# A change to a kernel

A Trainium2 kernel in raw Bass. Each change is traced through the code before it is run; then its result is given, and at the end why.

## The inputs

The reference program's inputs, by name, type and shape:

~~~text
x: float32 [1, 2048, 256]
ctx_768: float32 [1, 1601, 192]
mask_BxS2_bf1: bool [1, 1601]
L0_xattn_g_norm: float32 [256]
L0_xattn_null_kv: float32 [2, 64]
L0_xattn_Wq: float32 [256, 1024]
L0_xattn_Wkv: float32 [192, 2048]
L0_xattn_Wout: float32 [1024, 256]
L0_xattn_g_out: float32 [256]
L0_ffn_k0: bool [512, 1024]
L0_ffn_k1: bool [1024, 1024]
L0_ffn_k2: bool [1024, 256]
L0_ffn_s0: float32 []
L0_ffn_s1: float32 []
L0_ffn_s2: float32 []
~~~

## The kernel

This version passes the check below. Parts that the changes do not touch are left out, as marked.

~~~python
from contextlib import ExitStack
import concourse.bass as bass
from concourse import mybir
F32 = mybir.dt.float32
F32R = mybir.dt.float32r
U8 = mybir.dt.uint8
ALU = mybir.AluOpType
ACT = mybir.ActivationFunctionType
AX = mybir.AxisListType
P = 128
SEQ, DIM = 2048, 256
CTX, CDIM = 1601, 192
HEADS, HD = 16, 64
INNER = HEADS * HD
PAIRS = HEADS // 2
QT = SEQ // P
QB, QW = 4, 512
DC = DIM // P
KEYS = CTX + 1
KT = (KEYS + P - 1) // P
KPAD = KT * P
NULL_TILE, NULL_ROW = CTX // P, CTX % P
CAUG = CDIM + 2
C1 = CAUG - P
KCH = KPAD // 4
# ... lines 26 to 28 left out
MXJ = 4 * MXF + 1
QH = QT // 2
SW = QW // 2
FF = 1024
FK = FF // P
EPS = 1e-5
SCALE = float(HD) ** -0.5
# ... lines 36 to 40 left out
BY_VECTOR = {QB * PAIRS - 1: (5, 6, 7, 8)}
BY_TENSOR = {b: (12,) for b in range(QB * PAIRS - QB, QB * PAIRS - 1)} | {QB * PAIRS - 1: (11, 12)}
assert STEPS % 2 == 0 and (STEPS - RING // 2) % RING == 0
# ... lines 44 to 50 stand in the diff
REST_AT = {0: 9, 1: 12, 2: 9, 3: 8}
W1_AT = {17: (0, 1, 2), 18: (3, 4, 5), 21: (6,), 22: (7,)}
W0_AT = {17: (0, 1), 18: (2, 3)}
ONE_SUM = QB * PAIRS - 2
ALL_BY_VECTOR = CYCLES * (PAIRS - 1) + 18
def maxima_jobs(dn, qb, plain=False):
    at = MXJ - 1 if plain else REST_AT[qb]
    order = list(range(at)) + [MXJ - 1] + list(range(at, MXJ - 1))
    return [(dn, qb, i, k) for k, i in enumerate(order)]
def plan_pair(first, last):
    plan = [{"pre": [], "post": [], "C": [], "spare": []} for _ in range(CYCLES)]
# ... lines 62 to 78 left out
    for c in range(CYCLES):
        jobs = []
        if not last:
            jobs += [("K", 1, i) for i in range(4) if K_AT[i] == c] + [("Q", 1, i) for i in range(4) if Q_AT[i] == c]
# ... lines 83 to 87 left out
        for job in jobs:
            assert c not in (0, 7, 13, 20)
            plan[c]["spare"].append((y, job))
            y += 1
        if last and c in C_AT:
            assert x >= len(stream)
# ... lines 94 to 98 left out
PLAN_LAST, X_LAST, Y_LAST, _ = plan_pair(False, True)
assert X_FIRST == X_PAIR and THIRD_FIRST == THIRD_PAIR
def plan_head():
# ... lines 102 to 108 stand in the diff
        order += queries(c)
    for job in maxima_jobs(0, 0, True):
        order += [("SA",) + job, next(values)]
    for job in maxima_jobs(0, 1)[:HEAD_SA]:
        order += [("SA",) + job, next(values)]
        if job[3] == 0:
            order += [("MX", 0)]
# ... lines 116 to 122 stand in the diff
            x += 1
        else:
            out.append((y, job))
# ... lines 126 to 135 left out
def sums_of(b):
    return [kt for kt in range(KT) if kt not in BY_VECTOR.get(b, ()) + BY_TENSOR.get(b, ())]
def adds_of(b):
    tiles = sums_of(b)
    if b >= ONE_SUM:
        return [(0, tiles[0:2])] + [(0, (kt,)) for kt in tiles[2:]]
    chains = [(0, tiles[0:2]), (1, tiles[2:4])] + [(i % 2, (kt,)) for i, kt in enumerate(tiles[4:])]
# ... lines 143 to 145 left out
def freed_by(b, kt):
    return sums_until(b) + next(k for k, (_, tiles) in enumerate(adds_of(b)) if kt in tiles) + 1
def sums_job(plan, dn, qb):
    return next(y for at in plan for y, job in at["spare"] if job == ("L", dn, qb))
def seeds_until(step):
    k, odd = divmod(step, 2)
    if k < ALL_BY_VECTOR:
        return k + 1, 2 * k + 1 + odd
# ... lines 154 to 166 left out
def rows(g):
    return slice(HD * g, HD * g + HD)
def quarter(q):
    return slice(32 * q, 32 * q + 32)
def xattn_ffn_kernel(nc, x, ctx_in, mask, g_norm, null_kv, wq, wkv, wout, g_out, k0, k1, k2, s0, s1, s2, out):
    v_dram = nc.dram_tensor("v_scratch", [PAIRS, P, KT, P], F32, kind="Internal").ap()
# ... lines 173 to 176 left out
    with ExitStack() as es:
        def psum(name, shape):
            return es.enter_context(nc.psum_tensor(name, shape, F32))
        def sem(name):
            return es.enter_context(nc.semaphore(name))
        start = (nc.sbuf_base + 63) // 64 * 64
        at = {"": start}
        def sb(name, shape, dt=F32, region=""):
            size = 1
            for n in shape[1:]:
                size *= n
            size = (size * (1 if dt == U8 else 4) + 63) // 64 * 64
            t = nc.alloc_sbuf_tensor_at(name, shape, dt, offset=at[region])
            at[region] += size
            return t
# ... lines 192 to 212 left out
        wkp1 = [sb(f"wkp1_{u}", [C1, P]) for u in range(2)]
        qh, ql, kh, kl = [], [], [], []
        def operands(u):
            qh.append(sb(f"qh{u}", [P, SEQ], F32R))
            ql.append(sb(f"ql{u}", [P, SEQ], F32R))
            kh.append(sb(f"kh{u}", [P, KPAD], F32R))
            kl.append(sb(f"kl{u}", [P, KPAD], F32R))
# ... lines 220 to 223 left out
        cT0 = sb("cT0", [P, KPAD])
        cT1 = sb("cT1", [C1, KPAD])
        end_tail0 = at["tail1"] = at["head"] = at[""]
# ... lines 227 to 231 left out
        at["vp0"] = at[""]
        vp = [sb("vp0", [P, KT, P]), vp1]
        acc = [sb(f"acc{r}", [P, 2, QW]) for r in range(2)]
# ... lines 235 to 241 stand in the diff
        xs = sb("xs", [P, QT, DIM], region="head")
        mask8 = sb("mask8", [KT, P], U8, region="head")
        maskf = sb("maskf", [KT, P], region="head")
        grow = sb("grow", [DC, P], region="head")
        m13 = sb("m13", [P, KT], region="head")
        st = sb("st", [P, QT, 6], region="head")
        mv = sb("mv", [P, QT, 2], region="head")
        sd = sb("sd", [P, QT], region="head")
        rs = sb("rs", [P, QT], region="head")
        assert at["head"] <= end_head
        k0raw = sb("k0raw", [P, 2 * DC, FF], U8, region="spent")
        k1raw = sb("k1raw", [P, FK, FF], U8, region="spent")
        k2raw = sb("k2raw", [P, FK, DIM], U8, region="spent")
        gout = sb("gout", [P, DIM], region="spent")
        wo_sb = sb("wo_sb", [P, PAIRS, DIM], region="spent")
        at["sum"] = at["spent"]
        hf = [sb(f"hf{r}", [P, QW], region="spent") for r in range(2)]
        assert at["spent"] <= end_tail0, (at["spent"], end_tail0)
        xres = sb("xres", [P, QT, DIM], region="tail0")
        w0 = sb("w0", [P, DC, FF], F32R, region="tail0")
        w1 = [sb("w1_0", [P, FF], F32R, region="tail0")]
# ... lines 263 to 266 left out
        assert at["tail0"] <= end_spent, (at["tail0"], end_spent)
        at["late"] = end_all
        attn = [sb(f"attn{r}", [P, DIM], region="spent") for r in range(2)]
        assert at["spent"] <= end_tail0, (at["spent"], end_tail0)
        at["odd"] = end_all + (FK - 2) * FF * 4
        w1 += [sb(f"w1_{k}", [P, FF], F32R, region="late") for k in range(1, FK)]
# ... lines 273 to 278 stand in the diff
        ylo = sb("ylo", [P, DC, QW], F32R, region="tail1")
        h0hi = sb("h0hi", [P, FK, QW], F32R, region="tail1")
        assert at["tail1"] <= end_early
        h0lo = sb("h0lo", [P, FK, QW], F32R, region="tail1")
        assert at["tail1"] <= end_early + 3 * 2 * QW * 4
# ... lines 284 to 286 left out
        assert at["tail1"] <= end_all, (at["tail1"], end_all)
# ... lines 288 to 301 left out
        ps_v = [ps_s[1][:, g, :] for g in range(2)]
        ps_t = ps_o
        ps_f = [ps_x[:, 0, :], ps_x[:, 1, :], ps_s[1][:, 0, :]]
# ... lines 305 to 312 stand in the diff
        null_set = sem("null_set")
        maskf_made, maskT_made, m13_made, keybias_made = sem("maskf_made"), sem("maskT_made"), sem("m13_made"), sem("keybias_made")
        flag_made = sem("flag_made")
        ctx_masked = sem("ctx_masked")
        tr_made, tr_free = sem("tr_made"), sem("tr_free")
        vh_made, vh_free = sem("vh_made"), sem("vh_free")
        v_stored = [sem(f"v_stored{r}") for r in range(2)]
# ... lines 320 to 380 left out
        def pair_loop(eng, body):
            body(FIRST_PAIR, PLAN_FIRST, True, False)
            for n in range(1, PAIRS - 1):
# ... lines 384 to 389 left out
        def load_pair_weights(eng, n, u):
            c = n * P
            eng.dma_start(wqp[:, :, :], wq[:, bass.ds(c, P)].rearrange("(c p) n -> p c n", p=P)).then_inc(w_loaded[u], 16)
            eng.dma_start(wkp0[u][:, :], wkv[0:P, bass.ds(c, P)]).then_inc(w_loaded[u], 16)
            eng.dma_start(wkp1[u][0:CDIM - P, :], wkv[P:CDIM, bass.ds(c, P)]).then_inc(w_loaded[u], 16)
        @block.sync
        def _(sp):
            half = NULL_TILE // 2
            for h in range(2):
                tiles = slice(h * half, (h + 1) * half)
                sp.dma_start(ctxA[:, tiles, 0:CDIM], ctx_in[0, h * half * P:(h + 1) * half * P, :].rearrange("(t p) c -> p t c", p=P)).then_inc(ld_ctx[h], 16)
            sp.wait_ge(clear_ctx, 2)
            sp.dma_start(mask8[0:NULL_TILE, :], mask[0, 0:NULL_TILE * P].rearrange("(t p) -> t p", p=P)).then_inc(ld_mask, 16)
            sp.dma_start(mask8[NULL_TILE:KT, 0:NULL_ROW], mask[:, NULL_TILE * P:CTX]).then_inc(ld_mask, 16)
            sp.dma_start(ctxA[0:NULL_ROW, NULL_TILE, 0:CDIM], ctx_in[0, NULL_TILE * P:CTX, :]).then_inc(ld_ctx[2], 16)
# ... lines 405 to 408 left out
            sp.wait_ge(init, 4)
            row = CDIM - P
            for u in range(2):
                sp.dma_start(wkp1[u][row:row + 1, :].rearrange("a (h d) -> a h d", h=2),
# ... lines 413 to 430 stand in the diff
                sp.dma_start(m_dram[n, qb].rearrange("g (t w) -> (g t) w", w=P), rowbuf[qb % 2][:, :]).then_inc(shift_stored, 16)
            def spread_shift(n, qb):
                b = blocks(n, qb)
# ... lines 434 to 438 left out
                sp.dma_start(shift[qb % 2][:, :, :], m_dram[n, qb].unsqueeze(0).broadcast_to([P, 2, QW])).then_inc(shift_set[qb], 16)
# ... lines 440 to 442 left out
            def store_sums(n, qb):
                b = blocks(n, qb)
                sp.wait_ge(s_copied, b + 1)
                for g in range(2):
                    sp.dma_start(s_dram[n, qb, g].rearrange("(h w) -> h w", w=SW), s_sb[g * HD:g * HD + HD:32, :]).then_inc(s_stored, 16)
# ... lines 448 to 455 left out
            def spread_rec(n, qb):
                b = blocks(n, qb)
                sp.wait_ge(r_stored, 16 * (b + 1))
                for g in range(2):
                    sp.dma_start(rb[rows(g), :], r_dram[n, qb, g, :].unsqueeze(0).broadcast_to([HD, QW])).then_inc(r_loaded, 16)
# ... lines 461 to 466 stand in the diff
                    store_v(job[1] // 2)
                    stores += 1
                    if stores == 1:
                        spread_shift(0, 0)
                elif job[0] == "MX":
                    store_shift(0, 0)
# ... lines 473 to 478 stand in the diff
            def body(pair, plan, first, last):
                n, half, u = pair
                nn, nhalf, nu = after(pair)
# ... lines 482 to 488 left out
                if not last:
                    sp.dma_start(vp[nu][:, :, :], v_dram[nn]).then_inc(v_loaded[nu], 16)
# ... lines 491 to 504 left out
                if last:
                    sp.wait_ge(o_stored[0], 16 * (2 * PAIRS - 1))
# ... lines 507 to 513 left out
                if last:
                    sp.wait_ge(y0_var, 2)
                    sp.wait_ge(o_stored[1], 16 * (2 * PAIRS - 1))
# ... lines 517 to 536 left out
            for r in range(2):
                sp.wait_ge(o_stored[r], 16 * 2 * PAIRS)
# ... lines 539 to 547 left out
        def _(gp):
            gp.memset(ctxA[:, NULL_TILE, :], 0.0).then_inc(clear_ctx, 1)
# ... lines 550 to 552 left out
            gp.affine_select(out=ident[:, :], in_=ident[:, :], compare_op=ALU.not_equal, fill=1.0, base=0,
                             pattern=[[-1, P]], channel_multiplier=1).then_inc(ident_made, 1)
            gp.memset(ones[:, :], 1.0).then_inc(init, 1)
# ... lines 556 to 562 stand in the diff
            gp.memset(epscol[:, :], EPS)
            gp.memset(minus_one[:, :], -1.0)
            gp.memset(minus_half[:, :], -0.5)
            gp.memset(eps2col[:, :], EPS * EPS).then_inc(init, 1)
            gp.memset(ctxA[:, 0:NULL_TILE, CDIM + 1:CAUG], 0.0).then_inc(null_set, 1)
            gp.wait_ge(clear_ctx, 1)
            gp.affine_select(out=ctxA[:, NULL_TILE, CDIM + 1:CAUG], in_=ctxA[:, NULL_TILE, CDIM + 1:CAUG],
                             compare_op=ALU.not_equal, fill=1.0, base=-NULL_ROW, pattern=[[0, 1]],
                             channel_multiplier=1).then_inc(null_set, 1)
            gp.memset(mx[:, :, :], 0.0).then_inc(init, 1)
            def add(n, u, qb, k):
# ... lines 574 to 576 left out
                terms = [prob[:, slot(u, KT * qb + kt), :, :] for kt in tiles]
# ... lines 578 to 617 left out
            gp.sem_inc(sums_p, 1)
            gp.wait_ge(init, 6)
            pair_loop(gp, body)
            def root(i, r, n):
                gp.wait_ge(cv_made, n + 1)
                gp.tensor_tensor(cve[i % 2][:, r:r + 1], cmv[i % 2][:, r, 1:2], epscol[:, :], ALU.add).then_inc(cve_made, 1)
                gp.wait_ge(cve_made, n + 1)
                gp.tensor_tensor(crs[i % 2][:, r:r + 1], cve[i % 2][:, r:r + 1], minus_half[:, 0:1], ALU.pow).then_inc(crs_made, 1)
# ... lines 626 to 634 left out
        def _(act):
            act.sem_inc(p_made, S_BUFS)
            act.sem_inc(f_free, 3)
            def spare(c, j, job, pair):
                at = y_count(j, pair)
                ps = y_bank(c, j, pair)
                if job[0] in "KQ":
                    nxt, _, nu = after(pair)
                    act.wait_ge(y_job_made, at + 1)
                    if job[0] == "K":
                        cols = slice(job[2] * KCH, (job[2] + 1) * KCH)
                        act.activation(kh[nu][:, cols], ps[:, 0:KCH], ACT.Copy).then_inc(k_hi, 1)
                    else:
                        cols = slice(job[2] * QW, (job[2] + 1) * QW)
                        act.activation(qh[nu][:, cols], ps[:, :], ACT.Copy).then_inc(q_hi, 1)
                elif job[0] == "MX":
                    _, dn, qb = job
# ... lines 652 to 656 left out
                    act.activation(rowbuf[qb % 2][:, :], ps[0:8, 0:P], ACT.Copy, scale=-1.0).then_inc(row_made, 1)
                    act.wait_ge(row_made, b + 1)
                    act.sem_inc(y_job_free, 1)
                else:
                    _, dn, qb = job
# ... lines 662 to 665 left out
                    act.activation(s_sb[:, :], ps[:, 0:SW], ACT.Copy).then_inc(s_copied, 1)
                    act.wait_ge(s_copied, b + 1)
                    act.sem_inc(y_job_free, 1)
            def copy_o(n, qb, first):
# ... lines 670 to 673 left out
                act.activation(o_sb[qb % 2][:, :], ps_o[qb % 2][:, :], ACT.Copy).then_inc(o_copied, 1)
            def evac_v(h):
                kt, half = h // 2, h % 2
                act.wait_ge(vh_made, h + 1)
                if half == 0 and kt >= 2:
                    act.wait_ge(v_stored[kt % 2], 16 * (kt // 2))
                act.activation(vsb[kt % 2][:, half * 512:(half + 1) * 512], ps_v[h % 2],
                               ACT.Copy).then_inc(vh_free, 1)
            roots = iter(range(4))
            def root():
                c = next(roots)
# ... lines 685 to 690 stand in the diff
                if job[0] == "CT":
                    i = job[1]
                    tiles = min(2, KT - 2 * i)
                    cols = slice(2 * i * P, (2 * i + tiles) * P)
                    act.wait_ge(tr_made, i + 1)
                    act.activation(cT0[:, cols], ps_tr[i % 2][:, 0:tiles * P], ACT.Copy)
# ... lines 697 to 702 stand in the diff
                    act.wait_ge(tr_made, i + 1)
                    for c in range(DC):
                        copied = act.activation(xT[:, c, t * P:(t + 2) * P], ps_tr[i % 2][:, c * 2 * P:(c + 1) * 2 * P],
                                                ACT.Copy, scale=gcol[:, c:c + 1])
                    copied.then_inc(tr_free, 1)
# ... lines 708 to 717 stand in the diff
                if i == 0:
                    act.wait_ge(k_lo, 4 * PAIRS)
                    act.wait_ge(q_lo, QB * PAIRS)
                    act.dma_start(k1raw[:, :, :], k1.rearrange("(c p) n -> p c n", p=P)).then_inc(ld_raw, 16)
                elif i == 1:
                    act.dma_start(k0raw[:, :, :], k0.rearrange("(c p) n -> p c n", p=P)).then_inc(ld_raw, 16)
                elif i == 2:
                    act.dma_start(k2raw[:, :, :], k2.rearrange("(c p) n -> p c n", p=P)).then_inc(ld_raw, 16)
                elif i == 3:
                    act.dma_start(wo_sb[:, :, :], wout.rearrange("(c p) n -> p c n", p=P)).then_inc(ld_wo, 16)
                else:
                    act.dma_start(gout[:, :], g_out.unsqueeze(0).broadcast_to([P, DIM])).then_inc(ld_gout, 16)
            def last_sums():
                act.wait_ge(y_job_made, y_count(Y_LAST, LAST_PAIR) + 1)
                act.wait_ge(s_stored, 32 * (QB * PAIRS - 1))
                act.activation(s_sb[:, :], ps_last[:, 0:SW], ACT.Copy).then_inc(s_copied, 1)
# ... lines 734 to 738 left out
            def seed(n, c):
                if CYCLES * n + c >= ALL_BY_VECTOR:
                    return
                for s in (2 * c, 2 * c + 1):
                    qb, kt = s // KT, s % KT
                    if kt < 2:
# ... lines 745 to 752 left out
                    act.activation(ps_s[s % S_BUFS][:, heads, :], shift[qb % 2][:, heads, :], ACT.Copy).then_inc(seeded_a, 1)
            def body(pair, plan, first, last):
# ... lines 755 to 757 left out
                for c in range(CYCLES):
                    for s in (2 * c, 2 * c + 1):
                        kt = s % KT
# ... lines 761 to 770 left out
                        act.activation(prob[:, slot(u, s), :, :], ps_s[s % S_BUFS][:, :, :], ACT.Exp,
                                       bias=keybias[:, kt:kt + 1], scale=SCALE).then_inc(p_made, 1)
# ... lines 773 to 776 left out
                    if c == K_AT[0] and first:
                        for r in range(2):
                            act.wait_ge(v_stored[r], 16 * ((KT + 1 - r) // 2))
# ... lines 780 to 799 left out
                if last:
                    for h in range(2):
                        act.wait_ge(t_made, 2 * h + 2)
                        act.activation(yhi[:, :, 2 * h * P:(2 * h + 2) * P], ps_x[:, h, :].rearrange("p (c q) -> p c q", c=DC),
                                       ACT.Copy).then_inc(yhi_made, 2)
# ... lines 805 to 809 left out
            def round_y(b, t):
                act.wait_ge(t_made, turns_before(b) + t + 1)
                act.activation(yhi[:, :, t * P:(t + 1) * P], ps_t[t % 2][:, 0:DIM].rearrange("p (c q) -> p c q", c=DC),
                               ACT.Copy).then_inc(yhi_made, 1)
# ... lines 814 to 816 left out
            def relu(b, j, scale):
# ... lines 818 to 823 left out
                act.sem_inc(f_free, 1)
            def tail(b, with_next):
# ... lines 826 to 828 left out
                if start:
                    act.wait_ge(sums_p, sums_until(QB * PAIRS))
# ... lines 831 to 837 left out
                for m in range(DC):
                    j = 16 + m
                    act.wait_ge(f_made, 18 * b + j + 1)
                    act.activation(fT[m][:, :], ps_f[j % 3], ACT.Copy, scale=s2x8[:, :]).then_inc(fT_made, 1)
                    act.wait_ge(fT_made, DC * b + m + 1)
                    act.sem_inc(f_free, 1)
# ... lines 844 to 850 left out
        def _(dve):
            dve.sem_inc(c_free, 2)
            dve.sem_inc(out_stored[0], 16)
            dve.sem_inc(out_stored[1], 16)
            dve.sem_inc(t_free, 2)
            dve.sem_inc(h_free, 2)
# ... lines 857 to 862 left out
            dve.tensor_scalar(ctxA[:, :, CDIM], m13[:, :], -1.0, 1.0, ALU.mult, ALU.add).then_inc(flag_made, 1)
            dve.tensor_tensor(keybias[:, :], m13[:, :], ctxA[:, :, CDIM + 1], ALU.add).then_inc(keybias_made, 1)
# ... lines 865 to 868 left out
            for i in range(CT_N):
                if 2 * i == NULL_TILE:
                    dve.wait_ge(ld_ctx[2], 16)
                elif 2 * i % (NULL_TILE // 2) == 0:
                    dve.wait_ge(ld_ctx[4 * i // NULL_TILE], 16)
# ... lines 874 to 876 left out
            def statistics(c):
                dve.wait_ge(ld_x[c], 16)
                for t in range(4 * c, 4 * c + 4):
                    dve.bn_stats(st[:, t, :], xs[:, t, :]).then_inc(ln_stats, 1)
                dve.wait_ge(ln_stats, 4 * (c + 1))
                for t in range(4 * c, 4 * c + 4):
                    got = dve.bn_aggr(mv[:, t, :], st[:, t, :])
                got.then_inc(ln_var, 1)
            def normalise(c):
                dve.wait_ge(ln_sd, c + 1)
                dve.reciprocal(rs[:, 4 * c:4 * c + 4], sd[:, 4 * c:4 * c + 4]).then_inc(ln_rs, 1)
                dve.wait_ge(ln_rs, c + 1)
                dve.wait_ge(ln_var, c + 1)
                for t in range(4 * c, 4 * c + 4):
                    dve.tensor_scalar(xs[:, t, :], xs[:, t, :], mv[:, t, 0:1], rs[:, t:t + 1],
                                      ALU.subtract, ALU.mult).then_inc(ln_out, 1)
            def rest_of_keys(c, j, pair):
                nxt, _, nu = after(pair)
                cols = slice(c * KCH, (c + 1) * KCH)
                ps = y_bank(K_AT[c], j, pair)
                dve.wait_ge(k_hi, 4 * nxt + c + 1)
                dve.tensor_tensor(kl[nu][:, cols], ps[:, 0:KCH], kh[nu][:, cols].bitcast(F32), ALU.subtract).then_inc(k_lo, 1)
                dve.wait_ge(k_lo, 4 * nxt + c + 1)
                dve.sem_inc(y_job_free, 1)
            def rest_of_queries(c, j, pair):
                nxt, _, nu = after(pair)
                cols = slice(c * QW, (c + 1) * QW)
                ps = y_bank(Q_AT[c], j, pair)
                dve.wait_ge(q_hi, QB * nxt + c + 1)
                dve.tensor_tensor(ql[nu][:, cols], ps[:, :], qh[nu][:, cols].bitcast(F32), ALU.subtract).then_inc(q_lo, 1)
                dve.wait_ge(q_lo, QB * nxt + c + 1)
                dve.sem_inc(y_job_free, 1)
            def maxima(j, job, pair, ps, halves=None):
# ... lines 910 to 922 left out
                if k == MXJ - 1:
                    dve.wait_ge(x_free, at + 1)
                    if pair is None:
                        dve.wait_ge(init, 6)
# ... lines 927 to 933 left out
            def normalise_late(qb):
                b = blocks(PAIRS - 1, qb)
# ... lines 936 to 946 left out
            def statistics_of_block_0(i, j):
                at = x_count(j, LAST_PAIR)
                dve.wait_ge(x_made, at + 1)
                dve.wait_ge(pv_done, RING + STEPS * (PAIRS - 1))
# ... lines 951 to 954 left out
                    dve.tensor_copy(y0[:, t, :], ps_x[:, t % 2, 0:DIM]).then_inc(y0_step, 1)
                for t in range(2 * i, 2 * i + 2):
                    got = dve.bn_aggr(y0mv[0][:, t, :], y0st[:, t, :])
# ... lines 958 to 972 stand in the diff
                    maxima(j, job[1:], None, head_x(j))
            def attn_block_0(part):
                if part == 0:
# ... lines 976 to 978 left out
                    dve.tensor_tensor(y0[:, :, :], y0[:, :, :], gout[:, :].unsqueeze(1).broadcast_to([P, 4, DIM]), ALU.mult).then_inc(y0_step, 1)
                    return
                half = slice(2 * part - 2, 2 * part)
                dve.wait_ge(y0_step, 5)
                dve.tensor_tensor(xres[:, half, :], xres[:, half, :], y0[:, half, :], ALU.add).then_inc(y0_step, 1)
                dve.wait_ge(y0_step, 5 + part)
                for t in range(2 * part - 2, 2 * part):
                    dve.bn_stats(y0st[:, t, :], xres[:, t, :]).then_inc(y0_stats, 1)
                if part == 2:
# ... lines 988 to 991 left out
            def split_small_weights(q):
                if q == 0:
                    dve.wait_ge(ld_raw, 48)
                    dve.wait_ge(ld_g, 48)
                    dve.wait_ge(pv_done, RING + STEPS * (PAIRS - 1))
                    dve.tensor_scalar(s2x8[:, :], scol[:, 2:3], 8.0, None, ALU.mult).then_inc(s2_made, 1)
                cols = slice(q * DIM, (q + 1) * DIM)
                dve.tensor_tensor(w0[:, :, cols], k0raw[:, 0:DC, cols], k0raw[:, DC:2 * DC, cols], ALU.subtract).then_inc(w0_made, 1)
            def seed(n, c):
                alone = CYCLES * n + c >= ALL_BY_VECTOR
                for s in (2 * c, 2 * c + 1) if alone else (2 * c,):
                    qb, kt = s // KT, s % KT
# ... lines 1004 to 1041 left out
            def chain(b, k):
# ... lines 1043 to 1046 left out
                if k < 4:
# ... lines 1048 to 1050 left out
                    dve.sem_inc(stood, 1)
                    dve.bn_aggr(cmv[i % 2][:, 0, :], cst[i % 2][:, 0, :]).then_inc(cv_made, 1)
                if 1 <= k < 5:
                    i = k - 1
                    dve.wait_ge(crs_made, 8 * (b - 1) + ROOT[("A", i)] + 1)
                    dve.tensor_scalar(attn[i % 2][:, :], ps_c[i % 2][:, 0:DIM], cmv[i % 2][:, 0, 0:1], crs[i % 2][:, 0:1],
                                      ALU.subtract, ALU.mult).then_inc(c_free, 1)
# ... lines 1058 to 1061 left out
                    dve.sem_inc(stood, 1)
                    step(dve.bn_stats(cst[i % 2][:, 1, :], xr), ("B4", i))
                    dve.sem_inc(stood, 1)
                    dve.bn_aggr(cmv[i % 2][:, 1, :], cst[i % 2][:, 1, :]).then_inc(cv_made, 1)
                if 2 <= k < 6:
# ... lines 1067 to 1071 left out
                    dve.tensor_scalar(ysb[i % 2][:, :], xr, cmv[i % 2][:, 1, 0:1], crs[i % 2][:, 1:2],
                                      ALU.subtract, ALU.mult).then_inc(y_made, 1)
                if 4 <= k < 8:
                    rest_of_y(b, k - 4)
            def rest_of_y(b, t):
                dve.wait_ge(yhi_made, 4 * b + t + 1)
                dve.tensor_tensor(ylo[:, :, t * P:(t + 1) * P], ps_t[t % 2][:, 0:DIM].rearrange("p (c q) -> p c q", c=DC),
                                  yhi[:, :, t * P:(t + 1) * P].bitcast(F32), ALU.subtract).then_inc(y_split, 1)
                dve.wait_ge(y_split, 4 * b + t + 1)
                dve.sem_inc(t_free, 1)
            for h in range(2):
                dve.wait_ge(yhi_made, 2 * h + 2)
                dve.tensor_tensor(ylo[:, :, 2 * h * P:(2 * h + 2) * P], ps_x[:, h, :].rearrange("p (c q) -> p c q", c=DC),
                                  yhi[:, :, 2 * h * P:(2 * h + 2) * P].bitcast(F32), ALU.subtract).then_inc(y_split, 2)
            dve.wait_ge(y_split, 4)
            dve.sem_inc(t_free, 4)
            def split(b, j):
# ... lines 1089 to 1093 left out
                dve.tensor_tensor(lo[:, j % 8, :], hf[j % 2][:, :], hi[:, j % 8, :].bitcast(F32),
                                  ALU.subtract).then_inc(h_free, 1)
            def tail(b, with_next):
# ... lines 1097 to 1101 left out
                if start:
                    dve.wait_ge(sums_p, sums_until(QB * PAIRS))
# ... lines 1104 to 1114 left out
                for t in range(4):
# ... lines 1116 to 1120 left out
                    dve.sem_inc(t_free, 1)
# ... lines 1122 to 1131 left out
        def _(pe):
            pe.sem_inc(pv_done, RING)
# ... lines 1134 to 1137 left out
            pe.transpose(ps_o[1][:, 0:DC], grow[:, :], ident[0:DC, 0:DC]).then_inc(gT_made, 1)
            def project_v(h, part):
                kt, half = h // 2, h % 2
# ... lines 1141 to 1153 stand in the diff
                if k == 0:
                    pe.wait_ge(q_hi, QB * n + qb + 1)
                if k == 0 and qb == 0:
                    pe.wait_ge(k_hi, 4 * (n + 1))
                if i < MXJ - 1:
                    qt, chunk = 4 * qb + i // MXF, i % MXF
                    for g in range(2):
                        last = pe.matmul(ps[:, g, 0:MXW], qh[u][rows(g), qt * P:(qt + 1) * P],
                                         kh[u][rows(g), chunk * MXW:(chunk + 1) * MXW], start=True, stop=True)
                else:
                    for t in range(4):
                        for g in range(2):
                            last = pe.matmul(ps[:, g, t * MXR:(t + 1) * MXR], qh[u][rows(g), (4 * qb + t) * P:(4 * qb + t + 1) * P],
                                             kh[u][rows(g), MXF * MXW:KEYS], start=True, stop=True)
                last.then_inc(x_made, 1)
            def attn_out_0(i, j):
# ... lines 1170 to 1173 left out
                for t in range(2 * i, 2 * i + 2):
                    for k in range(PAIRS):
                        last = pe.matmul(ps_x[:, t % 2, 0:DIM], otb[:, k, t * P:(t + 1) * P], wo_sb[:, k, :],
                                         start=(k == 0), stop=(k == PAIRS - 1))
                last.then_inc(x_made, 1)
            def spare(c, j, job, pair, plan=None):
# ... lines 1180 to 1196 left out
                if job[0] == "K":
                    nxt, nhalf, nu = after(pair)
                    i = job[2]
                    if i == 0:
                        pe.wait_ge(w_loaded[nu], 48 * (nhalf + 1))
                        if pair is None:
                            pe.wait_ge(ld_null_k, 32)
                    cols = slice(i * KCH, (i + 1) * KCH)
# ... lines 1205 to 1209 left out
                elif job[0] == "Q":
                    i = job[2]
                    if pair is None:
                        pe.wait_ge(tr_free, CT_N + 2 * i + 2)
                    cols = slice(i * QW, (i + 1) * QW)
# ... lines 1215 to 1218 left out
                elif job[0] == "MX":
                    _, dn, qb = job
                    n = 0 if pair is None else pair[0] + dn
                    pe.wait_ge(mx_made, blocks(n, qb) + 1)
                    if pair is None:
                        pe.wait_ge(init, 6)
                    pe.matmul(ps[0:HD, 0:P], mx[:, qb % 2, :], ident[:, :], start=True, stop=True).then_inc(y_job_made, 1)
                else:
                    _, dn, qb = job
                    sums(ps, pair[0] + dn, qb)
            def sums(ps, n, qb):
                b = blocks(n, qb)
                terms = [prob[:, slot(n % 2, KT * qb + kt), :, :] for kt in BY_TENSOR.get(b, ())] + [acc[qb % 2]]
                for i, term in enumerate(terms):
                    if i == len(terms) - 1:
                        pe.wait_ge(sums_p, sums_until(b + 1))
                    for q in range(4):
                        cols = slice(q % 2 * SW, (q % 2 + 1) * SW)
                        last = pe.matmul(ps[quarter(q), 0:SW], ones[:, 0:32], term[:, q // 2, cols], start=(i == 0), stop=(i == len(terms) - 1))
                last.then_inc(y_job_made, 1)
            for n, job in HEAD:
                if job[0] == "CT":
# ... lines 1241 to 1244 left out
                    if i >= 2:
                        pe.wait_ge(tr_free, i - 1)
                    for k in range(min(2, KT - 2 * i)):
                        pe.transpose(ps_tr[i % 2][:, k * P:(k + 1) * P], ctxA[:, 2 * i + k, 0:P], ident[:, :])
                        last = pe.transpose(ps_tr[i % 2][0:C1, (2 + k) * P:(3 + k) * P], ctxA[:, 2 * i + k, P:CAUG], ident[:, :])
                    last.then_inc(tr_made, 1)
                    if i == CT_N - 1:
                        pe.wait_ge(tr_free, CT_N)
                elif job[0] == "XT":
                    t = 2 * job[1]
                    i = CT_N + job[1]
                    if t % 4 == 0:
                        pe.wait_ge(ln_out, t + 4)
                    pe.wait_ge(tr_free, i - 1)
                    for c in range(DC):
                        for k in range(2):
                            last = pe.transpose(ps_tr[i % 2][:, (2 * c + k) * P:(2 * c + k + 1) * P],
                                                xs[:, t + k, c * P:(c + 1) * P], ident[:, :])
# ... lines 1263 to 1268 stand in the diff
                    if n >= 2:
                        pe.wait_ge(x_free, n - 1)
                    maxima(n, job[1:], None, head_x(n))
# ... lines 1272 to 1274 left out
            pe.wait_ge(tr_free, CT_N + XT_N)
            def scores(n, u, s):
                qb, kt = s // KT, s % KT
                qs, ks = slice(qb * QW, (qb + 1) * QW), slice(kt * P, (kt + 1) * P)
# ... lines 1279 to 1281 left out
                for left, right in ((kh[u], qh[u]), (kl[u], qh[u]), (kh[u], ql[u])):
                    for g in range(2):
                        last = pe.matmul(ps_s[s % S_BUFS][:, g, :], left[rows(g), ks], right[rows(g), qs],
                                         start=False, stop=(right is ql[u]), skip_group_check=True)
                last.then_inc(s_made, 1)
            def values(n, u, s, plan, pair):
                qb, kt = s // KT, s % KT
                if kt == 0:
# ... lines 1290 to 1293 left out
                for g in range(2):
                    last = pe.matmul(ps_o[qb % 2][rows(g), :], vp[u][:, kt, rows(g)], prob[:, slot(u, s), g, :],
                                     start=(kt == 0), stop=(kt == KT - 1))
                last.then_inc(pv_done, 1)
            def last_sums(u):
# ... lines 1299 to 1302 left out
                for i, term in enumerate(terms):
                    for q in range(4):
                        cols = slice(q % 2 * SW, (q % 2 + 1) * SW)
# ... lines 1306 to 1395 left out
            def tail(b, with_next):
# ... lines 1397 to 1401 left out
                for m in range(8):
                    if start and m == 2:
                        pe.wait_ge(y_job_free, y_count(Y_LAST, LAST_PAIR))
                        pe.wait_ge(o_copied, QB * PAIRS)
# ... lines 1406 to 1443 left out
~~~

## The check

Each version is built for the chip and then run in the instruction-level simulator with its race detector on. The run must end, and the outputs must be finite and agree with the reference within bounds. A version can fail by a data race, a semaphore race, a deadlock, NaN or inf, wrong values, a read of memory that it has not written, or a refusal by the build. The simulator fills memory that was never written with NaN and refuses most reads of bytes that still belong to an earlier tile.

## Change 1, to the kernel above

~~~diff
--- before.py
+++ after.py
@@ -44,7 +44,9 @@
 assert MXF == 3 and 0 < MXR and MXR % 2 == 0 and 4 * MXR <= 512 and KPAD % 4 == 0
 CT_N = (KT + 1) // 2
 XT_N = QT // 2
-V_BESIDE_K = [0, 2, 2, 3]
+V_FIRST = 17
+V_CUT = 6 * P
+PARTS = {0: [("T1", 0), ("T3", 0)], 1: [("W", 0)], 2: [("W", 1)], 3: [("T1", 1), ("T3", 1)]}
 K_AT, Q_AT, MX_AT, L_AT, C_AT = (4, 5, 6, 10), (11, 14, 18, 19), (21, 3, 8, 16), (9, 15, 22, 2), (17, 18)
 RECIP_AT = (11, 17, 24, 4)
 HEAD_SA = 10
@@ -102,7 +104,8 @@
     values = iter([("V", h, part) for h in range(2 * KT) for part in range(2)])
     order = [("CT", i) for i in range(CT_N)]
     for c in range(4):
-        order += [("K", c)] + [next(values) for _ in range(V_BESIDE_K[c])]
+        order += [("P",) + part for part in PARTS[c]] + [("K", c)]
+    order += [next(values) for _ in range(V_FIRST)]
     def queries(c):
         return [("XT", 2 * c), next(values), ("XT", 2 * c + 1), next(values), ("Q", c), next(values)]
     for c in range(4):
@@ -116,7 +119,7 @@
     order += [job for job in values]
     out, x, y = [], 0, 0
     for job in order:
-        if job[0] in ("CT", "XT", "V"):
+        if job[0] in ("CT", "XT", "V", "P"):
             out.append((None, job))
         elif job[0] == "SA":
             out.append((x, job))
@@ -235,7 +238,7 @@
         end_all = at[""]
         assert end_all <= nc.sbuf_usable_end, end_all
         wv0 = sb("wv0", [P, INNER], region="head")
-        wv1 = sb("wv1", [C1, INNER], region="head")
+        wv1 = sb("wv1", [P, INNER], region="head")
         vsb = [sb(f"vsb{r}", [P, INNER], region="head") for r in range(2)]
         ctxA = sb("ctxA", [P, KT, CAUG], region="head")
         assert at["head"] <= end_early
@@ -273,6 +276,13 @@
         otb = sb("otb", [P, PAIRS, QW], region="late")
         acc_d = sb("acc_d", [P, 2, QW], region="sum")
         fT = [sb(f"fT{m}", [P, QW], region="shift") for m in range(DC)]
+        at["parts"] = end_all
+        chi0, clo0, c1 = [sb(name, [P, KPAD], F32R, region="parts") for name in ("chi0", "clo0", "c1")]
+        assert at["parts"] <= at["odd"]
+        at["parts"] = at["odd"] + FF * 4
+        whi = [sb(f"whi{r}", [P, INNER], F32R, region="parts") for r in range(2)]
+        wlo = [sb(f"wlo{r}", [P, INNER], F32R, region="parts") for r in range(2)]
+        assert at["parts"] <= at["late"]
         acc_odd = sb("acc_odd", [P, 2, QW], region="odd")
         assert at["late"] <= nc.sbuf_usable_end, (at["late"], nc.sbuf_usable_end)
         yhi = sb("yhi", [P, DC, QW], F32R, region="tail1")
@@ -305,8 +315,9 @@
         ps_last = ps_s[1][:, 1, :]
         ld_ctx = [sem(f"ld_ctx{c}") for c in range(3)]
         ld_mask, ld_x, ld_g = sem("ld_mask"), [sem(f"ld_x{c}") for c in range(4)], sem("ld_g")
-        ld_wv, ld_null_k, ld_null_v = sem("ld_wv"), sem("ld_null_k"), sem("ld_null_v")
+        ld_wv, ld_null_k = sem("ld_wv"), sem("ld_null_k")
         init = sem("init")
+        v_hi, v_lo, v_null, v_rest = sem("v_hi"), sem("v_lo"), sem("v_null"), sem("v_rest")
         ld_gn, gT_made, gcol_made = sem("ld_gn"), sem("gT_made"), sem("gcol_made")
         ident_made = sem("ident_made")
         clear_ctx = sem("clear_ctx")
@@ -413,18 +424,21 @@
                              null_kv[0:1, :].unsqueeze(1).broadcast_to([1, 2, HD])).then_inc(ld_null_k, 16)
             load_pair_weights(sp, 0, 0)
             load_x(1)
-            sp.dma_start(wv1[row + 1:row + 2, :].rearrange("a (h d) -> a h d", h=HEADS),
-                         null_kv[1:2, :].unsqueeze(1).broadcast_to([1, HEADS, HD])).then_inc(ld_null_v, 16)
             sp.dma_start(wv0[:, :], wkv[0:P, INNER:2 * INNER]).then_inc(ld_wv, 16)
-            sp.dma_start(wv1[0:CDIM - P, :], wkv[P:CDIM, INNER:2 * INNER]).then_inc(ld_wv, 16)
+            for r in range(2):
+                sp.dma_start(wv1[rows(r), :], wkv[P:CDIM, INNER:2 * INNER]).then_inc(ld_wv, 16)
             load_x(2)
             load_x(3)
             for c, s in enumerate((s0, s1, s2)):
                 sp.dma_start(scol[:, c:c + 1], s.unsqueeze(0).broadcast_to([P, 1])).then_inc(ld_g, 16)
             def store_v(kt):
                 sp.wait_ge(vh_free, 2 * (kt + 1))
-                sp.dma_start(v_dram[:, :, kt, :].rearrange("r p d -> p r d"),
-                             vsb[kt % 2][:, :].rearrange("p (r d) -> p r d", d=P)).then_inc(v_stored[kt % 2], 16)
+                keys = slice(0, NULL_ROW if kt == NULL_TILE else P)
+                sp.dma_start(v_dram[:, keys, kt, :].rearrange("r p d -> p r d"),
+                             vsb[kt % 2][keys, :].rearrange("p (r d) -> p r d", d=P)).then_inc(v_stored[kt % 2], 16)
+                if kt == NULL_TILE:
+                    sp.dma_start(v_dram[:, NULL_ROW + 1:P, kt, :].rearrange("r p d -> p r d"),
+                                 vsb[kt % 2][NULL_ROW + 1:P, :].rearrange("p (r d) -> p r d", d=P)).then_inc(v_rest, 16)
             def store_shift(n, qb):
                 b = blocks(n, qb)
                 sp.wait_ge(row_made, b + 1)
@@ -461,6 +475,9 @@
             def store_o(n, qb):
                 sp.wait_ge(norm_done, blocks(n, qb) + 1)
                 sp.dma_start(o_dram[n, :, qb * QW:(qb + 1) * QW], o_sb[qb % 2][:, :]).then_inc(o_stored[qb % 2], 16)
+            for g in range(2):
+                sp.dma_start(v_dram[:, NULL_ROW, NULL_TILE, rows(g)],
+                             null_kv[1:2, :].broadcast_to([PAIRS, HD])).then_inc(v_null, 16)
             stores = 1
             for _, job in HEAD:
                 if job[0] == "V" and job[1] % 2 and job[2]:
@@ -473,6 +490,8 @@
                     stores = 0
             for r in range(2):
                 sp.wait_ge(v_stored[r], 16 * ((KT + 1 - r) // 2))
+            sp.wait_ge(v_rest, 16)
+            sp.wait_ge(v_null, 32)
             sp.dma_start(vp[0][:, :, :], v_dram[0]).then_inc(v_loaded[0], 16)
             def load_ot(b):
                 sp.dma_start(otb[:, :, :], o_dram[:, :, bass.ds(b * QW, QW)].rearrange("k p q -> p k q")).then_inc(ot_loaded, 16)
@@ -556,7 +575,7 @@
             gp.wait_ge(init, 1)
             gp.wait_ge(ident_made, 2)
             gp.wait_ge(clear_ctx, 2)
-            gp.memset(wv1[CDIM - P:C1, :], 0.0).then_inc(init, 1)
+            gp.sem_inc(init, 1)
             for u in range(2):
                 gp.memset(wkp1[u][CDIM - P:C1, :], 0.0).then_inc(init, 1)
             gp.wait_ge(init, 4)
@@ -685,6 +704,16 @@
                 act.wait_ge(ln_var, c + 1)
                 act.activation(sd[:, 4 * c:4 * c + 4], mv[:, 4 * c:4 * c + 4, 1], ACT.Sqrt, scale=1.0 + EPS,
                                bias=eps2col[:, :]).then_inc(ln_sd, 1)
+            def high_part(what, r):
+                cols = slice(V_CUT, KPAD) if r else slice(0, V_CUT)
+                if what == "W":
+                    act.wait_ge(ld_wv, 48)
+                    act.activation(whi[r][:, :], (wv1 if r else wv0)[:, :], ACT.Copy).then_inc(v_hi, 1)
+                elif what == "T1":
+                    act.wait_ge(tr_free, CT_N)
+                    act.activation(chi0[:, cols], cT0[:, cols], ACT.Copy).then_inc(v_hi, 1)
+                else:
+                    act.activation(c1[rows(0), cols], cT1[rows(0), cols], ACT.Copy).then_inc(v_hi, 1)
             act.wait_ge(init, 5)
             act.activation(preload[:, 0:1], epscol[:, :], ACT.Sqrt)
             for n, job in HEAD:
@@ -697,6 +726,8 @@
                     act.activation(cT1[:, cols], ps_tr[i % 2][0:C1, 2 * P:(2 + tiles) * P], ACT.Copy).then_inc(tr_free, 1)
                     if i >= CT_N - 2:
                         root()
+                elif job[0] == "P":
+                    high_part(*job[1:])
                 elif job[0] == "XT":
                     t = 2 * job[1]
                     i = CT_N + job[1]
@@ -708,10 +739,10 @@
                 elif job[0] == "V":
                     if job[2]:
                         evac_v(job[1])
+                        if job[1] in (2, 4):
+                            root()
                 elif job[0] != "SA":
                     spare(0, n, ("MX", 0, 0) if job[0] == "MX" else (job[0], 0, job[1]), None)
-                    if job in (("K", 1), ("K", 2)):
-                        root()
                     if job == ("K", 3):
                         act.wait_ge(gcol_made, 1)
             def load_ffn_weights(i):
@@ -958,15 +989,29 @@
                 got.then_inc(y0_var, 1)
                 dve.wait_ge(y0_step, 2 * i + 2)
                 dve.sem_inc(x_free, 1)
+            low_parts = iter(range(1, 7))
+            def low_part(what, r):
+                dve.wait_ge(v_hi, next(low_parts))
+                cols = slice(V_CUT, KPAD) if r else slice(0, V_CUT)
+                if what == "W":
+                    dve.tensor_tensor(wlo[r][:, :], (wv1 if r else wv0)[:, :], whi[r][:, :].bitcast(F32), ALU.subtract).then_inc(v_lo, 1)
+                elif what == "T1":
+                    dve.tensor_tensor(clo0[:, cols], cT0[:, cols], chi0[:, cols].bitcast(F32), ALU.subtract).then_inc(v_lo, 1)
+                else:
+                    dve.tensor_tensor(c1[rows(1), cols], cT1[rows(0), cols], c1[rows(0), cols].bitcast(F32), ALU.subtract).then_inc(v_lo, 1)
             statistics(0)
             statistics(1)
             normalise(0)
-            normalise(1)
-            beside_k = {0: lambda: statistics(2), 1: lambda: statistics(3), 2: lambda: normalise(2), 3: lambda: normalise(3)}
             for j, job in HEAD:
                 if job[0] == "K":
                     rest_of_keys(job[1], j, None)
-                    beside_k[job[1]]()
+                    if job[1] == 3:
+                        statistics(2)
+                        statistics(3)
+                        for c in range(1, 4):
+                            normalise(c)
+                elif job[0] == "P":
+                    low_part(*job[1:])
                 elif job[0] == "Q":
                     rest_of_queries(job[1], j, None)
                 elif job[0] == "SA":
@@ -1141,13 +1186,17 @@
                 keys, cols = slice(kt * P, (kt + 1) * P), slice(half * 512, (half + 1) * 512)
                 if part == 0:
                     if h == 0:
-                        pe.wait_ge(ld_wv, 32)
-                        pe.wait_ge(ld_null_v, 16)
+                        pe.wait_ge(v_lo, 4)
+                    if h == 2 * (V_CUT // P):
+                        pe.wait_ge(v_lo, 6)
                     if h >= 2:
                         pe.wait_ge(vh_free, h - 1)
-                    pe.matmul(ps_v[h % 2], cT0[:, keys], wv0[:, cols], start=True, stop=False)
+                    pe.matmul(ps_v[h % 2], chi0[:, keys], whi[0][:, cols], start=True, stop=False)
+                    pe.matmul(ps_v[h % 2], clo0[:, keys], whi[0][:, cols], start=False, stop=False)
+                    pe.matmul(ps_v[h % 2], chi0[:, keys], wlo[0][:, cols], start=False, stop=False)
                 else:
-                    pe.matmul(ps_v[h % 2], cT1[:, keys], wv1[:, cols], start=False, stop=True).then_inc(vh_made, 1)
+                    pe.matmul(ps_v[h % 2], c1[:, keys], whi[1][:, cols], start=False, stop=False)
+                    pe.matmul(ps_v[h % 2], c1[:, keys], wlo[1][:, cols], start=False, stop=True).then_inc(vh_made, 1)
             def maxima(j, job, pair, ps):
                 dn, qb, i, k = job
                 n, _, u = pair if pair is not None and dn == 0 else after(pair)
@@ -1263,6 +1312,8 @@
                     last.then_inc(tr_made, 1)
                 elif job[0] == "V":
                     project_v(*job[1:])
+                elif job[0] == "P":
+                    continue
                 elif job[0] == "SA":
                     if n == 1:
                         pe.wait_ge(tr_free, CT_N + XT_N)
~~~

### Trace

1. Hunks in order.
- Constants: `V_BESIDE_K` goes; `V_FIRST = 17`, `V_CUT = 768` and `PARTS` arrive.
- `plan_head`: "P" jobs stand before each K, then 17 V parts; "P" is emitted with index None.
- `wv1` grows from 66 to 128 partitions.
- New region "parts": `chi0`, `clo0`, `c1`, `whi`, `wlo`.
- Semaphores `v_hi`, `v_lo`, `v_null`, `v_rest` are added; `ld_null_v` goes.
- Sync: `wv1` is loaded twice, the null value goes straight to `v_dram`, and tile 12 is stored in two pieces.
- Gpsimd: a memset becomes `sem_inc(init, 1)`.
- Scalar: `high_part`; two roots move to V jobs 2 and 4.
- Vector: `low_part`; statistics and normalisation move after K 3.
- Tensor: V is now five F32R matmuls, gated by `v_lo`.

2. Does the iterator `values` run dry? It holds 26 * 2 = 52 parts. `V_FIRST` takes 17, four `queries` take 3 each (12, total 29), and the plain maxima take MXJ = 13 (total 42). `HEAD_SA` takes 10, total 52. The last `next(values)` gives the last item exactly, and the closing list is empty. No StopIteration arises.

3. Space. KT = 13 and KPAD = 1664, so one [P, KPAD] tile takes 6656 bytes. Three take 19968, and "odd" starts at end_all + 6 * 4096 = 24576, so the first assert holds. The second start is 24576 + 4096 = 28672, and four tiles of 4096 end it at 45056. "late" holds seven `w1` tiles (28672) and `otb` (8 * 512 * 4 = 16384), which also ends at 45056. Equality satisfies `<=`. `acc_odd` covers 24576 to 28672, which the gap spares. `wv1` has unchanged bytes per partition.

4. Who overwrites "parts"? `w1_1` to `w1_5` overlap `chi0`, `clo0`, `c1`; `otb` overlaps `whi`, `wlo`. The `W1_AT` entries and the `otb` loads belong to the end. The last V matmul comes before the scores on the tensor queue, where matmuls complete in program order according to the Trainium skill's TensorE page. A late writer behind a `pv_done` value is therefore behind them. `v_stored` likewise puts the sync queue after `vh_free`, thus after every `vh_made`.

5. First writes and reads. `v_hi` order: T1 0 (1), T3 0 (2), W 0 (3), W 1 (4), T1 1 (5), T3 1 (6). `low_parts` yields 1 to 6 over the same HEAD order. `act.wait_ge(tr_free, CT_N)` stands before the first read of `cT0`, and `ld_wv` 48 is exactly three DMAs. The vector reads of `cT0`, `cT1` and `wv` inherit these through `v_hi`. The tensor engine at h = 0 waits `v_lo` 4, enough for columns 0 to 768 and both weights. Middle trip h = 12: kt = 6, columns from 768, guarded by `v_lo` 6. Last h = 25: kt = 12, columns 1536 to 1664, inside the second cut. All closed.

6. Does `c1` compute the right product? Rows 0 to 63 hold the high part, rows 64 to 127 the low part, and `wv1` carries the same 64 weight rows in both halves. So `c1` with `whi[1]` and `wlo[1]` gives all four products. The first 128 rows give hi*hi, lo*hi, hi*lo. Only lo*lo is dropped, which is small. The single start is the first matmul, the single stop the last; the output is 512 fp32, one bank.

7. Operand legality. `c1[rows(1), cols]` is written from two inputs that both start at partition 0, so the two-quadrant hang condition of the VectorE page is absent. The output starts at 64 with 64 partitions. Matmul operands are F32R on both sides, written as F32R tiles by scalar and vector; `bitcast(F32)` is used for reads.

8. Null key. CTX = 1601 gives tile 12, row 65. The old `wv1` rows 64 and 65 supplied zero and null_v. Now stores cover rows 0 to 64 and 66 to 127, and the two `v_null` DMAs cover row 65, both 64-column halves, all eight pairs. The three byte sets are disjoint. Before loading `vp[0]`, sync waits seven and six stores, `v_rest` 16 and `v_null` 32. Every later `vp` load follows on the same queue. Rows above 65 come from zeroed context, hence zero.

9. Does the extra read of `vsb[0]` by `v_rest` race with a reuse? Within the head, tile 12 is the last writer of `vsb[0]`. Afterwards the head bytes may be reused, and the scalar engine at c = 4 waits only `v_stored`, not `v_rest`. The assert `(STEPS - RING // 2) % RING == 0` with STEPS = 52 allows RING = 8 (104 slots of 4096 bytes do not fit). In cycle 4 the exponentials of steps 8 and 9 come first. Step 8 overwrites the slot of step 0, so it must follow the values of step 0, which need `vp[0]`, which sync loads after `v_rest`. The wait lines themselves are left out, but this slot reuse needs them. The order is transitive; the vector's `kl[1]` and `ql[1]` follow `k_hi` and `q_hi`, and it is `ql[1]` that lies over `vsb[0]`.

10. Removed memset: `init` reads 1 after ones, then `sem_inc` gives 2 and the two `wkp1` memsets 3 and 4. The immediate increment comes after `gp.wait_ge(init, 1)`, and init 4, the sum of all four increments, still requires both memsets. No bytes hang on the second count, since DMAs fill all of `wv1`.

11. Deadlock from moved statistics? Scalar calls root 0 and 1 at CT 5 and 6; vector runs statistics 0, 1, then normalise 0, needing only `ln_sd` 1. After K 3, vector runs statistics 2 and 3, then normalise 1 to 3, needing `ln_sd` 4. Scalar reaches roots 2 and 3 at V h = 2 and 4. Part 1 of h = 4 is index 9, within the first 17, so the tensor engine arrives without needing `ln_out`. At h = 4, scalar waits `v_stored[0]` 16, which needs only `vh_free` 2. XT 0 comes later. No cycle.

12. Sync's `stores` counter: "MX" comes after 43 values, index 42. The next stores are at indices 43, 47 and 51. The first makes `stores` 1 and calls `spread_shift(0, 0)`; it occurs. The scalar MX job depends on earlier SA jobs, among others, and not on these stores.

13. PSUM: V still uses `ps_s[1]`, with `vh_free` h - 1 before each reuse. V was already interleaved with XT and SA, so bank sharing has no new kind. Odd-step seeds come from scalar after its own last evacuation, while even ones go to the other buffer; part of the seed code is left out.

14. Weighing: no printed line yields a fault. The riskiest new access is the `v_rest` read of `vsb[0]`, closed by `sp.wait_ge(v_rest, 16)` before the `vp[0]` load and by slot reuse in cycle 4. Second is the exact-fit "parts" region. The forecast is that the version passes.

Verdict before the run: it passes the check (chance of passing: 83 in 100).

### Result

The version passed the check. It also gave the right result on a Trainium2 chip.

## Why change 1 passed

A near version deadlocked:

~~~text
DeadlockException: Deadlock detected!
simulate(): machine quiescent with 50 timeline(s) still parked — deadlock:
  core 0 I-196: parked on SemWait { wait: SyncWait { sync_type: semaphore, id: 131, ant_name: Some("vh_free"), wait_mode: sem_ge_imm, wait_value: Some(2), wait_reg: None }, receive_overhead_ns: 0 }
  core 0 I-2241: parked on SemWait { wait: SyncWait { sync_type: semaphore, id: 135, ant_name: Some("ln_var"), wait_mode: sem_ge_imm, wait_value: Some(3), wait_reg: None }, receive_overhead_ns: 8 }
[cut]
~~~

From that version to this one:

~~~diff
--- before.py
+++ after.py
@@ -740,8 +740,8 @@
                     if job[2]:
                         evac_v(job[1])
+                        if job[1] in (2, 4):
+                            root()
                 elif job[0] != "SA":
                     spare(0, n, ("MX", 0, 0) if job[0] == "MX" else (job[0], 0, job[1]), None)
-                    if job in (("K", 1), ("K", 2)):
-                        root()
                     if job == ("K", 3):
                         act.wait_ge(gcol_made, 1)
@@ -1007,7 +1007,7 @@
                     rest_of_keys(job[1], j, None)
                     if job[1] == 3:
-                        for c in (1, 2, 3):
-                            if c > 1:
-                                statistics(c)
+                        statistics(2)
+                        statistics(3)
+                        for c in range(1, 4):
                             normalise(c)
                 elif job[0] == "P":
~~~

The likeliest place to break is the order in which the scalar engine takes square roots. `root()` waits on `ln_var` at c + 1. The vector engine now runs `statistics(2)` and `statistics(3)` only after `rest_of_keys` of K 3, which waits for `k_hi` 4 from the scalar engine.

In the near version scalar called the third root beside K 1. There it waited for `ln_var` 3 and never reached the copy of K 3, so vector never reached `statistics(2)`. The message shows `ln_var` >= 3 parked (I-2241). I-196, parked on `vh_free` 2, is likely the first `store_v`, starved because V comes later.

`if job[1] in (2, 4): root()` prevents this. Those V jobs follow all four K jobs, so `k_hi` 4 and the vector engine's release come first. The rule comes from the code and the message: an in-order queue must not wait for something that another queue produces only after this queue's own later work.

The vector edit alone keeps `statistics(2)` behind K 3, so it would not break the cycle; the move of `root()` decides (the split cases were not run). The old kernel could keep roots beside K 1 and K 2 because `beside_k` ran `statistics(2)` after K 0 and `statistics(3)` after K 1.

The trace in hindsight. The forecast was right. Step 11 decided it: "Scalar reaches roots 2 and 3 at V h = 2 and 4", with part 1 of h = 4 at index 9, inside the first 17, and no `ln_out` needed before it. The recounts hold: 52 values, 45056 bytes on both sides of the exact fit, `v_hi` 1 to 6, stores at 43, 47 and 51. Steps 4, 9 and 13 rested partly on left-out lines: the late writers' waits, the slot reuse behind `v_rest`, and the scalar seeds. The pass leaves no race reported there in the simulator, and the chip run gave right values. Step 9's RING = 8 was inferred from the assert.

To carry over. When one engine's work is moved behind a later job, list every wait in the other queues whose value needs the moved work's increments and check that none stands before the instruction that releases that job.
